# A change to a kernel

A Trainium2 kernel in raw Bass. Each change is traced through the code before it is run; then its result is given, and at the end why.

## The inputs

From the reference program:

~~~python
kernel_name = 'mk_flamingo_gated_d1_seqx_r4_f274e8'
~~~

The reference program's inputs, by name, type and shape:

~~~text
x: float32 [4, 512, 256]
ctx_1024: float32 [4, 512, 256]
g_xattn: float32 [1]
g_ffn: float32 [1]
L0_xattn_igate_kernel: float32 [768, 4]
L0_xattn_igate_bias: float32 [4]
L0_xattn_fgate_kernel: float32 [768, 4]
L0_xattn_fgate_bias: float32 [4]
L0_xattn_outnorm_scale: float32 [256]
L0_ffn_gate_w: float32 [9, 256]
L0_ffn_dyn_gate_w: float32 [8, 128, 256]
L0_ffn_dyn_up_w: float32 [8, 128, 256]
L0_ffn_dyn_down_w: float32 [8, 256, 128]
L0_ffn_sh_gate_w: float32 [1, 512, 256]
L0_ffn_sh_up_w: float32 [1, 512, 256]
L0_ffn_sh_down_w: float32 [1, 256, 512]
~~~

## The kernel

This version passes the check below. Parts that the changes do not touch are left out, as marked.

~~~python
import concourse.bass as bass
from concourse import mybir
from contextlib import ExitStack
def gated_mlstm_moe_block(nc, A, out):
    fp32, f32r, bf16, i32 = (mybir.dt.float32, mybir.dt.float32r, mybir.dt.bfloat16, mybir.dt.int32)
    ALU = mybir.AluOpType
    ACT = mybir.ActivationFunctionType
    AX = mybir.AxisListType
    P = 128
    B, SEQ, HD = 4, 512, 256
    NH, DH = 4, 64
    DA = DH + 1
    NC = SEQ // P
    NT = B * NC
    T = B * SEQ
    KH = HD // P
    E, EI = 8, 128
    SI = 512
    IC = SI // P
    CAP = 320
    EJ = 3
    EROWS = [128, 128, 64]
    NV = 5
    AHEAD = 14
    GAP = 2
    SHIFT = 4096.0
    DVE_HOT = (2, 2, 2, 3)
    HS = SEQ // 2
    GR = 3
    NG = IC * 2
    HSTATS = (9, 17, 25, 30, 33)
    HNORM = (10, 18, 26, 31, 34)
    ADDX = (11, 19, 27, 32)
# ... lines 34 to 36 left out
    ROUTE = (17, 25, 33, 38)
    CHOOSE = (18, 26, 34, 39)
    PICK = (19, 27, 35, 40)
    COUNT = (20, 28, 36, 41)
    CAPAC = (21, 29, 37, 42)
    ONEHOT = (22, 30, 38, 43)
    LISTS = (23, 31, 38, 45)
    GATEUP = (18, 26, 34, 42)
    GRATE = (1, 1, 1, 2)
    DOWN = (24, 32, 40, 47)
    DSTEP = (2, 2, 2, 1)
# ... lines 48 to 51 left out
    LAST = max(down_at[-1], act_at[-1]) + 3
    QSCALE = float(DH) ** -0.5
    NEG = -1.0e30
    ctx = ExitStack()
    with ctx:
        def sb(name, shape, dt=fp32):
            return ctx.enter_context(nc.sbuf_tensor(name, shape, dt))
        def sem(name):
            return ctx.enter_context(nc.semaphore(name))
        def bank(name):
            return ctx.enter_context(nc.psum_tensor(name, [P, 512], fp32))
        def order(h):
            return (h % 2) * 2 + h // 2
        def due(t, starts, count=1, every=1):
            return [(b, i) for b in range(B) for i in range(count) if starts[b] + i * every == t]
        def at(t, times, count):
            return [divmod(u, count) for u, when in enumerate(times) if when == t]
        def due_half(t, starts):
            return [(b, i) for b, i in due(t, starts, 2) if b < B - 1] + [(B - 1, 0)] * (starts[B - 1] == t)
        head_parts = [(b, 0, NC) for b in range(B - 1)] + [(B - 1, 0, NC // 2), (B - 1, NC // 2, NC)]
        def bc(ap, axis, n):
            ap = ap.unsqueeze(axis)
            shape = list(ap.shape)
            shape[axis] = n
            return ap.to_broadcast(shape)
# ... lines 77 to 79 left out
        qT = sb("qT", [P, KH, T])
# ... lines 81 to 116 left out
        fmin, fabs, parts, u_row, w_row, n_row, av, av_lo = (act_sh[:, i // IC, i % IC, :] for i in range(2 * IC))
        fexp, av_hi = parts, fabs.bitcast(f32r)
        sig = sb("sig", [P, GR, 2, HS])
        a_row, negm = (sig[:, r, :, :].rearrange("p w s -> p (w s)") for r in range(2))
        sig_d = sig[:, :, :, :].rearrange("p r w s -> p r (w s)")
        m_row = sb("m_row", [P, SEQ])
        dec_row = sb("dec_row", [P, NC])
# ... lines 124 to 126 left out
        u_t = sb("u_t", [P, NC, B, NH])
        w_t = sb("w_t", [P, NC, B, NH])
        n_t = sb("n_t", [P, NC, B, NH])
        dec_t = sb("dec_t", [P, B, 2, NC])
        dexp = sb("dexp", [P, 2, NH * P])
        cmat = sb("cmat", [P, 2, NH * P])
        gi_row, gf_row = dexp[:, 0, :], dexp[:, 1, :]
        cs, mld = cmat[:, 0, :], cmat[:, 1, :]
# ... lines 135 to 170 left out
        before = sb("before", [P, NC, E])
# ... lines 172 to 208 left out
        s0_ps, s1_ps, d_ps, h_ps, t_ps, g_ps, u_ps, y_ps = (
            bank(s) for s in ("s0_ps", "s1_ps", "d_ps", "h_ps", "t_ps", "g_ps", "u_ps", "y_ps"))
# ... lines 211 to 214 left out
        qt_ps = [(s0_ps, d_ps), (s1_ps, t_ps)]
        gu_ps = [g_ps, u_ps]
        def x2T_bank(b, k):
            return (s0_ps, s1_ps)[k] if b == B - 1 else t_ps
        def route_bank(b):
            return x2T_bank(b, 0)[:, 0:NC * (E + 1)].rearrange("p (c e) -> p c e", c=NC)
        near_ps = h_ps[:, 0:NH * DA].rearrange("p (h d) -> p h d", h=NH)
        csum_ps = t_ps[:, 64:64 + NC * E].rearrange("p (c e) -> p c e", c=NC)
        slots_ps = t_ps[:, 128:128 + E * EJ * NV]
        x2_dram = nc.dram_tensor("x2_rows", (T, HD), fp32, kind="Internal").ap()
        x_v = A["x"].rearrange("p (b c) h -> b p c h", c=NC)
        v_v = A["ctx"].rearrange("p (b c) (h d) -> b p (c h) d", c=NC, h=NH)
        kT_v = A["ctxT"].rearrange("(k p) (b s) -> b p k s", p=P, s=SEQ)
        x2_v = x2_dram.rearrange("(p b c) h -> b p c h", c=NC, b=B)
        out_v = out[0:T, :].rearrange("(p b c) h -> b p c h", c=NC, b=B)
# ... lines 230 to 235 left out
        pool_step, dve_step, act_step = sem("pool_step"), sem("dve_step"), sem("act_step")
# ... lines 237 to 242 left out
        gate_w_ready = sem("gate_w_ready")
        var1_ready, rstd1_ready = sem("var1_ready"), sem("rstd1_ready")
        scale1_ready, q_ready = sem("scale1_ready"), sem("q_ready")
        qT_psum, qT_act, qT_dve = sem("qT_psum"), sem("qT_act"), sem("qT_dve")
        gates_psum, gf_ready, gi_ready = sem("gates_psum"), sem("gf_ready"), sem("gi_ready")
        softplus_ready = sem("softplus_ready")
        mrow_ready, exps_ready = sem("mrow_ready"), sem("exps_ready")
        drows_ready = sem("drows_ready")
        decsel_ready = sem("decsel_ready")
        cols_psum, cols_ready = sem("cols_psum"), sem("cols_ready")
        d_psum, dexp_ready = sem("d_psum"), sem("dexp_ready")
        scores_psum = sem("scores_psum")
# ... lines 255 to 281 left out
        def _(sp):
            for b in range(B):
                sp.dma_start(xs[:, b * NC:(b + 1) * NC, :], x_v[b]).then_inc(x_in[b], 16)
                sp.dma_start(kT[:, :, b * SEQ:(b + 1) * SEQ], kT_v[b]).then_inc(k_in[b], 16)
            for b in range(B):
                sp.dma_start(v_aug[:, b * NC:(b + 1) * NC, :, 0:DH].rearrange("p c h d -> p (c h) d"),
# ... lines 288 to 307 left out
        def _(pool):
            done = [0]
            def step(ins):
                done[0] += 1
                ins.then_inc(pool_step, 1)
                pool.wait_ge(pool_step, done[0])
# ... lines 314 to 337 left out
            pool.iota(spare_row[:, :], pattern=[[0, 1]], base=T - int(SHIFT), channel_multiplier=1,
                      allow_small_or_imprecise_dtypes=True)
            pool.iota(val[:, :, 0:1], pattern=[[0, NT * E], [0, 1]], base=-int(SHIFT), channel_multiplier=NT,
                      allow_small_or_imprecise_dtypes=True)
            pool.iota(val[:, :, 1:2].rearrange("p (n e) v -> p n (e v)", e=E), pattern=[[1, NT], [0, E]],
                      base=0, channel_multiplier=0,
                      allow_small_or_imprecise_dtypes=True).then_inc(consts_ready, 1)
            def rsqrt(m, src, dst, ready, count, signal):
                pool.wait_ge(ready, count)
                pool.tensor_tensor(dst[:, 0:m], src[:, 0:m], m_half[:, 0:m], ALU.pow).then_inc(signal, 1)
            def scaled_v(n):
                b, c = divmod(n, NC)
                if n >= 2:
                    pool.wait_ge(near_psum, n - 1)
                pool.tensor_tensor(uv[:, n % 2, :, :], v_aug[:, n, :, :], bc(u_t[:, c, b, :], 2, DA),
                                   ALU.mult).then_inc(uv_ready, 1)
            def times_up(b, i):
                m = NG * b + i
                pool.wait_ge(gated_ready, m + 1)
                if b >= 2 and i == 0:
                    pool.wait_ge(y_psum, NC * (b - 1))
                pool.tensor_tensor(act_sh[:, b % 2, i % IC, (i // IC) * HS:(i // IC + 1) * HS], sig[:, m % GR, 0, :],
                                   sig[:, m % GR, 1, :], ALU.mult).then_inc(act_ready, 1)
            def add_x(b, i):
                c = slice(i * NC // 2, (i + 1) * NC // 2)
                pool.wait_ge(z_ready, 2 * b + i + 1)
                if b == 0 and i == 0:
                    pool.wait_ge(tanh_ready, 1)
                z = heads[:, b % 2, c, :, 0:DH]
                xb = xs[:, b * NC:(b + 1) * NC, :].rearrange("p c (h d) -> p c h d", h=NH)[:, c, :, :]
                step(pool.tensor_tensor(z, z, bc(out_scale[:, :].rearrange("p (h d) -> p h d", h=NH), 1, NC // 2),
                                        ALU.mult))
                pool.tensor_tensor(xb, z, xb, ALU.add).then_inc(x1_ready, 1)
            def one_hots(b, c):
                pool.wait_ge(pk_ready, b + 1)
                if b >= 1:
                    pool.wait_ge(slots_psum, b)
                for m in range(c * E, (c + 1) * E):
                    last = pool.tensor_scalar(onehot[:, m, :], iota1[:, :], pk[:, m:m + 1], None, ALU.is_equal)
                last.then_inc(onehot_pool, 1)
            for b in range(B):
                c = slice(b * NC, (b + 1) * NC)
                rsqrt(NC, var_eps[:, c], rstd[:, c], var1_ready, b + 1, rstd1_ready)
            pool.wait_ge(cols_ready, 1)
            pool.wait_ge(v_in, 16 * B)
            pool.wait_ge(ones_ready, 1)
            scaled_v(0)
            for t in range(LAST):
                if t % 2 == 1 and (t + 1) // 2 < NT:
                    scaled_v((t + 1) // 2)
                for u in at(t, act_at, NG):
                    times_up(*u)
                for p, (b, c0, c1) in enumerate(head_parts):
                    if HSTATS[p] == t:
                        g = slice(c0 * NH, c1 * NH)
                        rsqrt((c1 - c0) * NH, var_eps[:, g], rstd[:, g], hvar_ready, p + 1, hrstd_ready)
                for u in due_half(t, ADDX):
                    add_x(*u)
# ... lines 396 to 400 left out
            def gather(first, last):
                for i in range(first, min(last, E * EJ)):
                    e, j = divmod(i, EJ)
                    pool.indirect_dma_start(
                        out=rows[e][0:EROWS[j], j, :], out_offset=None, in_=x2_dram[:, :],
                        in_offset=bass.IndirectOffsetOnAxis(ap=slot_g[0:EROWS[j], i:i + 1], axis=0),
                        bounds_check=T - 1, oob_is_err=False).then_inc(gathered[e], 16)
            def scatter_add(e):
                if e == 0:
                    pool.wait_ge(slots_ready, 2)
                pool.wait_ge(ys_ready, e + 1)
                if e >= 1:
                    pool.wait_ge(added, 16 * EJ * e)
                for j in range(EJ):
                    pool.indirect_dma_start(
                        out=out[:, :], out_offset=bass.IndirectOffsetOnAxis(
                            ap=slot_s[0:EROWS[j], e * EJ + j:e * EJ + j + 1], axis=0),
                        in_=rows[e][0:EROWS[j], j, :], in_offset=None,
                        bounds_check=T + P - 1, oob_is_err=True, compute_op=ALU.add).then_inc(added, 16)
# ... lines 420 to 430 left out
        def _(act):
            done = [0]
            def step(ins):
                done[0] += 1
                ins.then_inc(act_step, 1)
                act.wait_ge(act_step, done[0])
            act.dma_start(w_gates[:, :, :], A["w_gates"]).then_inc(small_in, 16)
            act.dma_start(b_rows[:, :], A["b_rows"]).then_inc(small_in, 16)
            act.dma_start(g_pair[:, :], A["g_pair"].partition_broadcast(P)).then_inc(small_in, 16)
            act.dma_start(out_scale[:, :], A["out_scale"].partition_broadcast(P)).then_inc(small_in, 16)
            act.dma_start(w_route[:, :, :], A["w_route"]).then_inc(small_in, 16)
            for i in range(B + 2):
                if i < B:
                    act.wait_ge(scale1_ready, i + 1)
                    if i >= 2:
                        act.wait_ge(qT_psum, KH * (i - 1))
                    for c in range(NC):
                        n = i * NC + c
                        last = act.activation(normed[:, i % 2, c, :], xs[:, n, :], ACT.Identity,
                                              scale=hscale[:, n:n + 1], bias=hshift[:, n:n + 1])
                    last.then_inc(q_ready, 1)
                if 1 <= i <= B:
                    b = i - 1
                    act.wait_ge(qT_psum, KH * b + 1)
                    act.copy(qT[:, 0, b * SEQ:(b + 1) * SEQ], qt_ps[b % 2][0][:, :]).then_inc(qT_act, 1)
                if i >= 2:
                    b = i - 2
                    act.wait_ge(gates_psum, b + 1)
                    act.copy(gf_row[32 * b:32 * b + 32, :], gate_ps[b][32:64, :]).then_inc(gf_ready, 1)
            act.wait_ge(gf_ready, B)
            step(act.activation(fabs[:, :], gf_row[:, :], ACT.Abs, bias=b_rows[:, 1:2]))
            step(act.activation(fexp[:, :], fabs[:, :], ACT.Exp, scale=-1.0))
            act.activation(fabs[:, :], fexp[:, :], ACT.Ln, bias=1.0).then_inc(softplus_ready, 1)
            act.wait_ge(mrow_ready, 1)
            act.activation(n_row[:, :], mld[:, :], ACT.Exp, scale=-1.0)
            act.activation(dec_row[:, 1:NC], dec_row[:, 1:NC], ACT.Exp)
            for c in range(NC):
                s = slice(c * P, (c + 1) * P)
                if c >= 1:
                    act.activation(w_row[:, s], negm[:, s], ACT.Exp, bias=m_row[:, c * P - 1:c * P])
                last = act.activation(u_row[:, s], a_row[:, s], ACT.Exp, bias=negm[:, (c + 1) * P - 1:(c + 1) * P])
            last.then_inc(exps_ready, 1)
            act.wait_ge(parts_ready, 1)
            act.wait_ge(row_masks_ready, 1)
            act.activation(dl[:, :], parts[:, :], ACT.Identity, scale=is_a[:, :], bias=is_m[:, :])
            act.activation(dr[:, :, order(0), :], parts[:, :].rearrange("p (c s) -> p c s", c=NC), ACT.Identity,
                           scale=m_head[:, 0:1], bias=a_head[:, 0:1]).then_inc(dl_ready, 1)
            act.wait_ge(cols_psum, 1)
            for dst, src, c0 in ((u_t, s0_ps, 0), (w_t, d_ps, 1), (n_t, h_ps, 0)):
                act.copy(dst[:, c0:NC, :, :],
                         src[:, :].rearrange("p (c b r) -> p c b r", c=NC, b=B)[:, c0:NC, :, 0:NH])
            act.copy(dec_t[:, :, :, :].rearrange("p b a c -> p (b a c)"), y_ps[:, 0:B * 2 * NC]).then_inc(cols_ready, 1)
            act.wait_ge(small_in, 16 * 5)
            act.activation(tanh_g[:, :], g_pair[:, :], ACT.Tanh).then_inc(tanh_ready, 1)
            def decay(n):
                act.wait_ge(d_psum, n + 1)
                if n >= 2:
                    act.wait_ge(c_ready, n - 1)
                act.activation(dexp[:, n % 2, :], d_ps[:, :], ACT.Exp).then_inc(dexp_ready, 1)
            def norm_heads(b, i):
                hb = heads[:, b % 2, :, :, :].rearrange("p c h d -> p (c h) d")
                act.wait_ge(hscale_ready, b + 1)
                for g in range(i * NC * NH // 2, (i + 1) * NC * NH // 2):
                    last = act.activation(hb[:, g, 0:DH], hb[:, g, 0:DH], ACT.Identity, scale=hscale[:, g:g + 1],
                                          bias=hshift[:, g:g + 1])
                last.then_inc(z_ready, 1)
            def norm_rows(b):
                act.wait_ge(scale2_ready, b + 1)
                if b >= 2:
                    act.wait_ge(x2_stored[b - 2], 16)
                    act.wait_ge(x2T_psum, KH * (b - 1))
                for c in range(NC):
                    last = act.activation(normed[:, b % 2, c, :], xs[:, b * NC + c, :], ACT.Identity,
                                          scale=scale2[:, c:c + 1], bias=shift2[:, c:c + 1])
                last.then_inc(x2_ready, 1)
            def copy_x2T(b, k):
                act.wait_ge(x2T_psum, KH * b + k + 1)
                act.copy(x2T[:, k, b * SEQ:(b + 1) * SEQ], x2T_bank(b, k)[:, :]).then_inc(x2T_ready, 1)
            def copy_route(b):
                act.wait_ge(route_psum, b + 1)
                if b >= 2:
                    act.wait_ge(t9_ready, b - 1)
                act.copy(logit[:, b % 2, :, :], route_bank(b)).then_inc(route_read, 1)
            def gate_sigmoid(b, i):
                m = NG * b + i
                act.wait_ge(gu_psum, m + 1)
                if m >= GR:
                    act.wait_ge(act_ready, m - GR + 1)
                act.activation(sig[:, m % GR, 0, :], gu_ps[m % 2][:, 0:HS], ACT.Tanh, scale=0.5)
                act.copy(sig[:, m % GR, 1, :], gu_ps[m % 2][:, HS:2 * HS]).then_inc(sig_ready, 1)
            for t in range(LAST):
                if t % 2 == 0 and t // 2 < NT:
                    decay(t // 2)
                for u in at(t, act_at, NG):
# ... lines 525 to 534 left out
                for b, _ in due(t, CHOOSE):
                    act.wait_ge(lsh_ready, b + 1)
                    act.activation(ex[:, :, :], lsh[:, :, :], ACT.Exp).then_inc(ex_ready, 1)
                for b, _ in due(t, CAPAC):
                    act.wait_ge(t9_ready, b + 1)
                    act.activation(e9[:, :, :], t9[:, :, :], ACT.Exp).then_inc(e9_ready, 1)
            def copy_xgT(e):
                act.wait_ge(xgT_psum, e + 1)
                if e >= 2:
                    act.wait_ge(du_psum, e - 1)
                act.copy(xgT[:, e % 2, 0, :], s0_ps[:, 0:CAP])
                act.copy(xgT[:, e % 2, 1, :], d_ps[:, 0:CAP]).then_inc(xgT_ready, 1)
            def weigh(e):
                act.wait_ge(dy_psum, e + 1)
                for j in range(EJ):
                    src = y_ps[:, j * HD:(j + 1) * HD] if j < 2 else t_ps[0:EROWS[2], 0:HD]
                    last = act.activation(rows[e][0:EROWS[j], j, :], src, ACT.Copy,
                                          scale=slot_w[0:EROWS[j], e * EJ + j:e * EJ + j + 1])
                last.then_inc(ys_ready, 1)
            for e in range(E + 1):
                if e < E:
                    copy_xgT(e)
                    act.wait_ge(dg_psum, e + 1)
                    if e >= 2:
                        act.wait_ge(dact_ready, e - 1)
                    act.activation(sig_d[:, e % 2, 0:CAP], g_ps[:, 0:CAP], ACT.Tanh, scale=0.5).then_inc(dsig_ready, 1)
                if e >= 1:
                    weigh(e - 1)
        @block.tensor
        def _(pe):
            pe.wait_ge(consts_ready, 1)
            def gates_k(b):
                pe.wait_ge(k_in[b], 16)
                for m in range(KH):
                    pe.matmul(gate_ps[b][0:64, :], w_rows[:, KH + m, :, :, :].rearrange("p q j h -> p (q j h)"),
                              kT[:, m, b * SEQ:(b + 1) * SEQ], start=(m == 0), stop=False)
            def gates_q(b):
                pe.wait_ge(qT_act, b + 1)
                pe.wait_ge(qT_dve, b + 1)
                for m in range(KH):
                    last = pe.matmul(gate_ps[b][0:64, :], w_rows[:, m, :, :, :].rearrange("p q j h -> p (q j h)"),
                                     qT[:, m, b * SEQ:(b + 1) * SEQ], start=False, stop=(m == KH - 1))
                last.then_inc(gates_psum, 1)
            for b in range(B):
                pe.wait_ge(q_ready, b + 1)
                if b >= 2:
                    pe.wait_ge(qT_act, b - 1)
                    pe.wait_ge(qT_dve, b - 1)
                for k, dst in enumerate(qt_ps[b % 2]):
                    for c in range(NC):
                        last = pe.transpose(dst[:, c * P:(c + 1) * P], normed[:, b % 2, c, k * P:(k + 1) * P],
                                            ident[:, :])
                    last.then_inc(qT_psum, 1)
                if b == 0:
                    pe.wait_ge(gate_w_ready, 1)
                gates_k(b)
                if b >= 1:
                    gates_q(b - 1)
            gates_q(B - 1)
            pe.wait_ge(exps_ready, 1)
            for row, dst, c0 in ((u_row, s0_ps, 0), (w_row, d_ps, 1), (n_row, h_ps, 0)):
                for c in range(c0, NC):
                    pe.transpose(dst[:, c * P:(c + 1) * P], row[:, c * P:(c + 1) * P], ident[:, :])
            pe.wait_ge(decsel_ready, 1)
            pe.matmul(y_ps[:, 0:B * 2 * NC], par_sel[:, :], dec_sel[:, :, :, :].rearrange("p b a c -> p (b a c)"),
                      start=True, stop=True).then_inc(cols_psum, 1)
            pe.wait_ge(drows_ready, 1)
            pe.wait_ge(dl_ready, 1)
            pe.wait_ge(cols_ready, 1)
            pe.wait_ge(v_in, 16 * B)
            pe.wait_ge(ones_ready, 1)
            def scores(n):
                b, c = divmod(n, NC)
                tok = slice(n * P, (n + 1) * P)
                r = slice(32 * b, 32 * b + 32)
                if n >= 1:
                    pe.wait_ge(dexp_ready, n)
                pe.matmul(d_ps[:, :], dl[r, c * P:(c + 1) * P], dr[r, c, :, :].rearrange("p h s -> p (h s)"),
                          start=True, stop=False)
                pe.matmul(d_ps[:, :], ident_b[:, :], causal_b[:, :, :].rearrange("p h s -> p (h s)"),
                          start=False, stop=True).then_inc(d_psum, 1)
                if n >= 1:
                    pe.wait_ge(far_ready, n)
                for h in range(NH):
                    g = slice(DH * (h % 2), DH * (h % 2) + DH)
                    i = h // 2
                    last = pe.matmul(qk_ps[h % 2][:, i * P:(i + 1) * P], kT[g, i, tok], qT[g, i, tok],
                                     start=True, stop=True)
                if c > 0:
                    pe.wait_ge(state_ready, n)
                    for i in range(2):
                        last = pe.matmul(far_ps[i], qT[:, i, tok], state[:, (n - 1) % 2, i, :], start=True, stop=True)
                last.then_inc(scores_psum, 1)
            def near(n):
                if n >= 0:
                    pe.wait_ge(c_ready, n + 1)
# ... lines 631 to 633 left out
                for h in range(NH if n >= 0 else 0):
                    last = pe.matmul(near_ps[:, h, :], cmat[:, n % 2, order(h) * P:(order(h) + 1) * P],
                                     v_aug[:, n, h, :], start=True, stop=True)
                if n + 1 < NT:
                    pe.wait_ge(uv_ready, n + 2)
                    for h in range(NH):
                        g = slice(DH * (h % 2), DH * (h % 2) + DH)
                        last = pe.matmul(kv_ps[g, h // 2, :], v_aug[:, n + 1, h, 0:DH], uv[:, (n + 1) % 2, h, :],
                                         start=True, stop=True)
                last.then_inc(near_psum, 1)
            def transpose_x2(b, k):
                pe.wait_ge(x2_ready, b + 1)
                if b == B - 1:
                    pe.wait_ge(far_ready, NT)
                elif k >= 1:
                    pe.wait_ge(x2T_ready, KH * b + k)
                elif b >= 1:
                    pe.wait_ge(slots_read, b)
                for c in range(NC):
                    last = pe.transpose(x2T_bank(b, k)[:, c * P:(c + 1) * P], normed[:, b % 2, c, k * P:(k + 1) * P],
                                        ident[:, :])
                last.then_inc(x2T_psum, 1)
            def route(b):
                pe.wait_ge(x2T_ready, KH * (b + 1))
                for c in range(NC):
                    s = slice((b * NC + c) * P, (b * NC + c + 1) * P)
                    for k in range(KH):
                        last = pe.matmul(route_bank(b)[:, c, :], x2T[:, k, s], w_route[:, k, :],
                                         start=(k == 0), stop=(k == KH - 1))
                last.then_inc(route_psum, 1)
            def count(b):
                pe.wait_ge(valid_ready, b + 1)
                pe.wait_ge(route_read, b + 1)
                if b >= 1:
                    pe.wait_ge(slots_read, b)
                pe.matmul(csum_ps, ones_b[:, :], bc(carry_b[:, :], 1, NC), start=True, stop=False)
                for k in range(1, NC):
                    pe.matmul(csum_ps[:, k:NC, :], ones_b[:, :], valid_b[:, 0:NC - k, :], start=False, stop=False)
                pe.matmul(csum_ps, tri_b[:, :], valid_b[:, :, :], start=False, stop=True).then_inc(csum_psum, 1)
            def list_slots(b):
                pe.wait_ge(onehot_ready, sum(DVE_HOT[:b + 1]))
                pe.wait_ge(onehot_pool, NC * (b + 1) - sum(DVE_HOT[:b + 1]))
                pe.wait_ge(val_ready, EJ * (b + 1))
                pe.wait_ge(csum_read, b + 1)
                for e in range(E):
                    for c in range(NC):
                        m = c * E + e
                        last = pe.matmul(slots_ps[:, e * EJ * NV:(e + 1) * EJ * NV], onehot[:, m, :],
                                         val_j[:, m, :, :].rearrange("p j v -> p (j v)"),
                                         start=(c == 0), stop=(c == NC - 1))
                last.then_inc(slots_psum, 1)
            def gate_up(b, i):
                m = NG * b + i
                s = slice(b * SEQ + (i // IC) * HS, b * SEQ + (i // IC + 1) * HS)
                w_i = slice((i % IC) * P, (i % IC + 1) * P)
                pe.wait_ge(x2T_ready, KH * (b + 1))
                if m == 0:
# ... lines 691 to 698 left out
            def down(b, c):
                pe.wait_ge(act_ready, NG * b + IC * (c // (NC // 2) + 1))
                if b * NC + c >= 1:
                    pe.wait_ge(o_ready, b * NC + c)
                for i in range(IC):
                    last = pe.matmul(y_ps[:, 0:HD], act_sh[:, b % 2, i, c * P:(c + 1) * P], wd_sh[:, i, :],
                                     start=(i == 0), stop=(i == IC - 1))
                last.then_inc(y_psum, 1)
            for t in range(LAST):
                n = t // 2
                if t % 2 == 0 and n < NT:
                    scores(n)
                if t % 2 == 1 and n <= NT:
                    near(n - 1)
                for u in at(t, gate_up_at, NG):
# ... lines 714 to 724 left out
            def spread(e):
                pe.wait_ge(gathered[e], 16 * EJ)
                if e >= 1:
                    pe.wait_ge(xgT_ready, e)
                for k, dst in ((0, s0_ps), (1, d_ps)):
                    for t in range(EJ):
                        m = EROWS[t]
                        last = pe.transpose(dst[:, t * P:t * P + m], rows[e][0:m, t, k * P:(k + 1) * P],
                                            ident[0:m, 0:m])
                last.then_inc(xgT_psum, 1)
            def expert_gate_up(e):
                pe.wait_ge(xgT_ready, e + 1)
                if e >= 1:
                    pe.wait_ge(dact_ready, e)
                for w, dst, signal in ((0, g_ps, dg_psum), (1, u_ps, du_psum)):
                    for k in range(KH):
                        last = pe.matmul(dst[:, 0:CAP], wgu_dyn[:, w, e, k, :], xgT[:, e % 2, k, :],
                                         start=(k == 0), stop=(k == KH - 1))
                    last.then_inc(signal, 1)
            def expert_down(e):
                pe.wait_ge(dact_ready, e + 1)
                if e >= 1:
                    pe.wait_ge(ys_ready, e)
                for t in range(EJ):
                    m = EROWS[t]
                    dst = y_ps[:, t * HD:(t + 1) * HD] if t < 2 else t_ps[0:m, 0:HD]
                    last = pe.matmul(dst, act_d[:, e % 2, t * P:t * P + m], wd_dyn[:, e, :], start=True, stop=True)
                last.then_inc(dy_psum, 1)
            pe.wait_ge(w_dyn_in, 32)
            pe.wait_ge(gated_ready, NG * B)
            pe.wait_ge(o_ready, NT)
            pe.wait_ge(slots_read, B)
            spread(0)
# ... lines 758 to 763 left out
        def _(dve):
            done = [0]
            def step(ins):
                done[0] += 1
                ins.then_inc(dve_step, 1)
                dve.wait_ge(dve_step, done[0])
            def count(ins):
                done[0] += 1
                ins.then_inc(dve_step, 1)
                return done[0]
            stats_done = [0]
            def variance(m, width, eps, mean=mean):
                dve.tensor_tensor(st_s[:, 0:m], st[:, 0:m, 1], st[:, 0:m, 4], ALU.add)
                dve.tensor_tensor(st_v[:, 0:m], st[:, 0:m, 2], st[:, 0:m, 5], ALU.add)
                step(dve.tensor_tensor(st_d[:, 0:m], st[:, 0:m, 1], st[:, 0:m, 4], ALU.subtract))
                dve.tensor_scalar(mean[:, 0:m], st_s[:, 0:m], 0.5, None, ALU.mult)
                dve.tensor_scalar(st_v[:, 0:m], st_v[:, 0:m], 1.0 / width, eps, ALU.mult, ALU.add)
                step(dve.scalar_tensor_tensor(out=st_d2[:, 0:m], in0=st_d[:, 0:m], scalar=0.25, in1=st_d[:, 0:m],
                                              op0=ALU.mult, op1=ALU.mult))
# ... lines 783 to 786 left out
            def gate_weights():
                dve.wait_ge(small_in, 16 * 5)
                for m in range(KH):
                    for q in range(2):
                        wq, wk, wv = (bc(w_gates[:, m + KH * i, q * NH:(q + 1) * NH], 1, 8) for i in range(3))
                        dve.tensor_copy(w_rows[:, m, q, :, :], wq)
                        last = dve.tensor_tensor(w_rows[:, KH + m, q, :, :], wk, wv, ALU.add)
                last.then_inc(gate_w_ready, 1)
            def row_masks():
                dve.wait_ge(consts_ready, 1)
                dve.tensor_reduce(head_of[:, :], row_of[:, :, :], AX.X, ALU.add)
                dve.tensor_reduce(pair_row[:, :, :].rearrange("p b a -> p (b a)"),
                                  row_of[:, :, :].rearrange("p (a r) (b j) -> p b j a r", a=2, j=8)[:, :, 0, :, :],
                                  AX.X, ALU.add)
                step(dve.tensor_reduce(rep_of[:, :], row_of[:, :, :].rearrange("p h (b j) -> p j b h", j=8), AX.XY, ALU.add))
                dve.tensor_tensor(is_a[:, :], rep_of[:, 0:1], rep_of[:, 1:2], ALU.add)
                dve.tensor_tensor(is_m[:, :], rep_of[:, 2:3], rep_of[:, 3:4], ALU.add)
                dve.tensor_tensor(is_hi[:, :], rep_of[:, 0:1], rep_of[:, 2:3], ALU.add)
                dve.tensor_tensor(is_lo[:, :], rep_of[:, 1:2], rep_of[:, 3:4], ALU.add)
                step(dve.tensor_tensor(parity[:, :], head_of[:, 0:2], head_of[:, 2:4], ALU.add))
                for a in range(2):
                    dve.tensor_copy(par_sel[:, a * DH:(a + 1) * DH], parity[:, a:a + 1].to_broadcast([P, DH]))
                dve.tensor_tensor(hi_less_lo[:, :], is_hi[:, :], is_lo[:, :], ALU.subtract)
                dve.tensor_tensor(m_head[:, :], head_of[:, :], is_m[:, :].to_broadcast([P, NH]), ALU.mult)
                dve.tensor_tensor(a_head[:, :], head_of[:, :], is_a[:, :].to_broadcast([P, NH]), ALU.mult).then_inc(
                    row_masks_ready, 1)
            for i in range(B + 2):
                if i < B:
                    dve.wait_ge(x_in[i], 16)
                    for c in range(NC):
                        last = dve.bn_stats(st[:, c, :], xs[:, i * NC + c, :])
                    step(last)
                    cols = slice(i * NC, (i + 1) * NC)
                    variance(NC, HD, 1e-5, mean[:, cols])
                    dve.tensor_tensor(var_eps[:, cols], st_v[:, 0:NC], st_d2[:, 0:NC], ALU.add).then_inc(var1_ready, 1)
                if 1 <= i <= B:
                    b = i - 1
                    cols = slice(b * NC, (b + 1) * NC)
                    dve.wait_ge(rstd1_ready, b + 1)
                    dve.tensor_copy(hscale[:, cols], rstd[:, cols])
                    dve.scalar_tensor_tensor(out=hshift[:, cols], in0=mean[:, cols], scalar=-1.0, in1=rstd[:, cols],
                                             op0=ALU.mult, op1=ALU.mult).then_inc(scale1_ready, 1)
                if i == 1:
                    gate_weights()
                    row_masks()
                if i >= 2:
                    b = i - 2
                    dve.wait_ge(qT_psum, KH * b + 2)
                    dve.tensor_copy(qT[:, 1, b * SEQ:(b + 1) * SEQ], qt_ps[b % 2][1][:, :]).then_inc(qT_dve, 1)
            for b in range(B):
                dve.wait_ge(gf_ready, b + 1)
                dve.tensor_copy(gi_row[32 * b:32 * b + 32, :], gate_ps[b][0:32, :]).then_inc(gi_ready, 1)
            dve.wait_ge(gi_ready, B)
            step(dve.tensor_scalar(fmin[:, :], gf_row[:, :], b_rows[:, 1:2], 0.0, ALU.add, ALU.min))
            dve.wait_ge(softplus_ready, 1)
            step(dve.tensor_tensor(fmin[:, :], fmin[:, :], fabs[:, :], ALU.subtract))
            step(dve.tensor_tensor_scan(cs[:, :], ones_row[:, :], fmin[:, :], 0.0, ALU.mult, ALU.add))
            step(dve.scalar_tensor_tensor(out=a_row[:, :], in0=gi_row[:, :], scalar=b_rows[:, 0:1], in1=cs[:, :],
                                          op0=ALU.add, op1=ALU.subtract))
            step(dve.tensor_tensor_scan(m_row[:, :], ones_row[:, :], a_row[:, :], -3.0e38, ALU.mult, ALU.max))
            dve.tensor_tensor(dec_row[:, 1:NC], m_row[:, P - 1:(NC - 1) * P:P], m_row[:, 2 * P - 1:NC * P:P],
                              ALU.subtract)
            dve.tensor_tensor(mld[:, :], cs[:, :], m_row[:, :], ALU.add)
            dve.tensor_scalar(negm[:, :], m_row[:, :], -1.0, None, ALU.mult).then_inc(mrow_ready, 1)
            dve.wait_ge(mrow_ready, 1)
            step(dve.tensor_scalar(av[:, :], a_row[:, :], is_a[:, :], None, ALU.mult))
            step(dve.scalar_tensor_tensor(out=av[:, :], in0=negm[:, :], scalar=is_m[:, :], in1=av[:, :],
                                          op0=ALU.mult, op1=ALU.add))
            dve.tensor_copy(av_hi[:, :], av[:, :])
            step(dve.tensor_scalar(av_lo[:, :], av[:, :], is_lo[:, :], None, ALU.mult))
            dve.scalar_tensor_tensor(out=parts[:, :], in0=av_hi[:, :].bitcast(fp32), scalar=hi_less_lo[:, :],
                                     in1=av_lo[:, :], op0=ALU.mult, op1=ALU.add).then_inc(parts_ready, 1)
            dve.wait_ge(exps_ready, 1)
            dve.tensor_tensor(dec_sel[:, :, :, 1:NC].rearrange("p b a c -> p (b a) c"),
                              bc(pair_row[:, :, :].rearrange("p b a -> p (b a)"), 2, NC - 1),
                              bc(dec_row[:, 1:NC], 1, 2 * B), ALU.mult).then_inc(decsel_ready, 1)
            dve.wait_ge(parts_ready, 1)
            for h in range(1, NH):
                last = dve.tensor_scalar(dr[:, :, order(h), :], parts[:, :].rearrange("p (c s) -> p c s", c=NC),
                                         m_head[:, h:h + 1], a_head[:, h:h + 1], ALU.mult, ALU.add)
            last.then_inc(drows_ready, 1)
            dve.wait_ge(tanh_ready, 1)
            dve.tensor_scalar(half_gf[:, :], tanh_g[:, 1:2], 0.5, None, ALU.mult)
            step(dve.tensor_scalar(out_scale[:, :], out_scale[:, :], tanh_g[:, 0:1], None, ALU.mult))
            def decay_scores(n):
                b, c = divmod(n, NC)
                dve.wait_ge(scores_psum, n + 1)
                dve.wait_ge(dexp_ready, n + 1)
                if n >= 2:
                    dve.wait_ge(near_psum, n)
                for a in range(2):
                    m = slice(a * 2 * P, (a + 1) * 2 * P)
                    last = dve.scalar_tensor_tensor(out=cmat[:, n % 2, m], in0=qk_ps[a], scalar=QSCALE,
                                                    in1=dexp[:, n % 2, m], op0=ALU.mult, op1=ALU.mult)
                last.then_inc(c_ready, 1)
                if c > 0:
                    for i in range(2):
                        last = dve.tensor_tensor(far[:, n % 2, 2 * i:2 * i + 2, :],
                                                 far_ps[i].rearrange("p (h d) -> p h d", h=2),
                                                 bc(w_t[:, c, b, 2 * i:2 * i + 2], 2, DA), ALU.mult)
                    last.then_inc(far_ready, 1)
                else:
                    dve.memset(far[:, n % 2, :, :], 0.0).then_inc(far_ready, 1)
            def new_state(n):
                b, c = divmod(n, NC)
                dve.wait_ge(near_psum, n + 1)
                if n == 0:
                    dve.wait_ge(spare_zero, 16)
                if n >= 2:
                    dve.wait_ge(scores_psum, n)
                if c == 0 or c == NC - 1:
                    for a in range(2):
                        g, d = slice(DH * a, DH * a + DH), slice(DA * a, DA * a + DA)
                        last = dve.tensor_copy(state[g, n % 2, :, d], kv_ps[g, :, :])
                    last.then_inc(state_ready, 1)
                else:
                    dve.wait_ge(state_ready, n)
                    for i in range(2):
                        for a in range(2):
                            g, d = slice(DH * a, DH * a + DH), slice(DA * a, DA * a + DA)
                            last = dve.scalar_tensor_tensor(
                                out=state[g, n % 2, i, d], in0=state[g, (n - 1) % 2, i, d],
                                scalar=dec_t[g, b, i, c:c + 1], in1=kv_ps[g, i, :], op0=ALU.mult, op1=ALU.add)
                    last.then_inc(state_ready, 1)
            def join(n):
                b, c = divmod(n, NC)
                dve.wait_ge(near_psum, n + 2)
                dve.wait_ge(far_ready, n + 1)
                if b >= 2 and c == 0:
                    dve.wait_ge(x1_ready, 2 * (b - 1))
                dve.scalar_tensor_tensor(
                    out=heads[:, b % 2, c, :, :].rearrange("p h d -> p (h d)"),
                    in0=far[:, n % 2, :, :].rearrange("p h d -> p (h d)"), scalar=QSCALE,
                    in1=h_ps[:, 0:NH * DA], op0=ALU.mult, op1=ALU.add).then_inc(heads_ready, 1)
                dve.wait_ge(heads_ready, n + 1)
                for h in range(NH):
                    last = dve.bn_stats(st_h[:, c * NH + h, :], heads[:, b % 2, c, h, 0:DH])
                stats_done[0] = count(last)
            def head_stats(p, b, c0, c1):
                g = slice(c0 * NH, c1 * NH)
                hb = heads[:, b % 2, :, :, :].rearrange("p c h d -> p (c h) d")[:, g, :]
                ch = "p (c h) -> p c h"
# ... lines 929 to 933 left out
                a_max = count(dve.tensor_tensor(den[:, g].rearrange(ch, h=NH), den[:, g].rearrange(ch, h=NH),
                                                n_t[:, c0:c1, b, :], ALU.max))
                difs = count(dve.tensor_tensor(st_d[:, g], st_h[:, g, 1], st_h[:, g, 4], ALU.subtract))
                m2 = count(dve.tensor_tensor(st_v[:, g], st_h[:, g, 2], st_h[:, g, 5], ALU.add))
# ... lines 938 to 951 left out
                dve.tensor_scalar(var_eps[:, g], st_v[:, g], 1e-6, None, ALU.add).then_inc(hvar_ready, 1)
            def head_norm(p, b, c0, c1):
                g = slice(c0 * NH, c1 * NH)
                dve.wait_ge(hrstd_ready, p + 1)
                if b >= 1:
# ... lines 957 to 964 left out
                hb = heads[:, b % 2, :, :, :].rearrange("p c h d -> p (c h) d")
                for i in range(c0 * NH, c1 * NH):
                    last = dve.tensor_scalar(hb[:, i, 0:DH], hb[:, i, 0:DH], hscale[:, i:i + 1], hshift[:, i:i + 1],
                                             ALU.mult, ALU.add)
                step(last)
                z = heads[:, b % 2, c0:c1, :, 0:DH]
                xb = xs[:, b * NC + c0:b * NC + c1, :].rearrange("p c (h d) -> p c h d", h=NH)
                step(dve.tensor_tensor(z, z, bc(out_scale[:, :].rearrange("p (h d) -> p h d", h=NH), 1, c1 - c0),
                                       ALU.mult))
                dve.tensor_tensor(xb, z, xb, ALU.add).then_inc(x1_ready, 1)
            def norm2_stats(b):
                dve.wait_ge(x1_ready, 2 * (b + 1))
                for c in range(NC):
                    last = dve.bn_stats(st[:, c, :], xs[:, b * NC + c, :])
                step(last)
                variance(NC, HD, 1e-5, mean2)
                dve.tensor_tensor(var2[:, :], st_v[:, 0:NC], st_d2[:, 0:NC], ALU.add).then_inc(var2_ready, 1)
# ... lines 982 to 1095 left out
            def weights(b):
# ... lines 1097 to 1101 left out
                dve.wait_ge(dve_step, inverse)
                scale = count(dve.tensor_scalar(rsum[:, :], rsum[:, :], half_gf[:, :], None, ALU.mult))
                kept = count(dve.tensor_tensor(rw[:, :, :], rw[:, :, :], kf, ALU.mult))
                dve.wait_ge(dve_step, scale)
                step(dve.tensor_tensor(sdyn[:, :], sdyn[:, :], rsum[:, :], ALU.mult))
                step(dve.tensor_tensor(rw[:, :, :], rw[:, :, :], bc(sdyn[:, :], 2, E), ALU.mult))
# ... lines 1108 to 1118 left out
                for j in range(EJ):
                    dve.scalar_tensor_tensor(out=val_j[:, :, j, :], in0=bc(tile_j[:, :], 2, NV), scalar=float(j),
                                             in1=vb, op0=ALU.is_equal,
                                             op1=ALU.mult).then_inc(val_ready, 1)
            def one_hots(b, c):
                m = slice(c * E, (c + 1) * E)
                dve.tensor_tensor(onehot[:, m, :], bc(iota1[:, :], 1, E), bc(pk[:, m], 2, P),
                                  ALU.is_equal).then_inc(onehot_ready, 1)
            def add_slots(b):
                dve.wait_ge(slots_psum, b + 1)
                sf = slots[:, :, :, :].rearrange("p e j v -> p (e j v)")
                dve.tensor_tensor(sf, sf, slots_ps, ALU.add).then_inc(slots_read, 1)
                dve.wait_ge(slots_read, b + 1)
            def gated(b, i):
                m = NG * b + i
                dve.wait_ge(sig_ready, m + 1)
                dve.scalar_tensor_tensor(out=sig[:, m % GR, 0, :], in0=sig[:, m % GR, 0, :], scalar=1.0,
                                         in1=gu_ps[m % 2][:, 0:HS], op0=ALU.add, op1=ALU.mult).then_inc(gated_ready, 1)
            def shared_out(b, c):
                n = b * NC + c
                dve.wait_ge(y_psum, n + 1)
                dve.scalar_tensor_tensor(out=xs[:, n, :], in0=y_ps[:, 0:HD], scalar=w_shared[:, n:n + 1],
                                         in1=xs[:, n, :], op0=ALU.mult, op1=ALU.add).then_inc(o_ready, 1)
            for t in range(LAST):
                n = t // 2
                if t % 2 == 0 and n < NT:
                    decay_scores(n)
                if t % 2 == 1 and 1 <= n <= NT:
                    join(n - 1)
                if t % 2 == 1 and n < NT:
                    new_state(n)
                for u in at(t, act_at, NG):
                    gated(*u)
                for u in at(t - 1, down_at, NC):
                    shared_out(*u)
                for p, part in enumerate(head_parts):
                    if HSTATS[p] == t:
                        head_stats(p, *part)
                for p, part in enumerate(head_parts):
                    if HNORM[p] == t:
                        head_norm(p, *part)
                for b, _ in due(t, STATS2):
                    norm2_stats(b)
                for b, _ in due(t, NORM2):
                    norm2(b)
                for b, _ in due(t, CHOOSE):
                    choose(b)
                for b, _ in due(t, PICK):
                    pick(b)
                for b, _ in due(t, CAPAC):
                    capacity(b)
                    weights(b)
                for b, _ in due(t, ONEHOT):
                    for c in range(DVE_HOT[b]):
                        one_hots(b, c)
                for b, _ in due(t, LISTS):
                    add_slots(b)
                if t == LISTS[B - 1]:
# ... lines 1177 to 1184 left out
            for e in range(E):
                dve.wait_ge(dsig_ready, e + 1)
                step(dve.scalar_tensor_tensor(out=sig_d[:, e % 2, 0:CAP], in0=sig_d[:, e % 2, 0:CAP], scalar=1.0,
                                              in1=g_ps[:, 0:CAP], op0=ALU.add, op1=ALU.mult))
                dve.wait_ge(du_psum, e + 1)
                if e >= 2:
                    dve.wait_ge(dy_psum, e - 1)
                dve.tensor_tensor(act_d[:, e % 2, :], sig_d[:, e % 2, 0:CAP], u_ps[:, 0:CAP],
                                  ALU.mult).then_inc(dact_ready, 1)
def kernel(**inputs):
# ... lines 1195 to 1198 left out
    P, KH = 128, 2
    def lay(t):
        return np.ascontiguousarray(t)
# ... lines 1202 to 1206 left out
    laid = {
# ... lines 1208 to 1216 left out
        "b_rows": lay(np.tile(np.stack([a["L0_xattn_igate_bias"], a["L0_xattn_fgate_bias"]], axis=1), (32, 1))),
# ... lines 1218 to 1222 left out
    aps = {k: nc.dram_tensor(f"in_{k}", v.shape, fp32, kind="ExternalInput").ap() for k, v in laid.items()}
    out = nc.dram_tensor("out_rows", (2048 + P, 256), fp32, kind="ExternalOutput").ap()
# ... lines 1225 to 1228 left out
~~~

## The check

Each version is built for the chip and then run in the instruction-level simulator with its race detector on. The run must end, and the outputs must be finite and agree with the reference within bounds. A version can fail by a data race, a semaphore race, a deadlock, NaN or inf, wrong values, a read of memory that it has not written, or a refusal by the build. The simulator fills memory that was never written with NaN and refuses most reads of bytes that still belong to an earlier tile.

## Change 1, to the kernel above

~~~diff
--- before.py
+++ after.py
@@ -462,21 +462,23 @@
             step(act.activation(fexp[:, :], fabs[:, :], ACT.Exp, scale=-1.0))
             act.activation(fabs[:, :], fexp[:, :], ACT.Ln, bias=1.0).then_inc(softplus_ready, 1)
             act.wait_ge(mrow_ready, 1)
-            act.activation(n_row[:, :], mld[:, :], ACT.Exp, scale=-1.0)
-            act.activation(dec_row[:, 1:NC], dec_row[:, 1:NC], ACT.Exp)
+            tile = [slice(c * P, (c + 1) * P) for c in range(NC)]
             for c in range(NC):
-                s = slice(c * P, (c + 1) * P)
-                if c >= 1:
-                    act.activation(w_row[:, s], negm[:, s], ACT.Exp, bias=m_row[:, c * P - 1:c * P])
-                last = act.activation(u_row[:, s], a_row[:, s], ACT.Exp, bias=negm[:, (c + 1) * P - 1:(c + 1) * P])
+                last = act.activation(u_row[:, tile[c]], a_row[:, tile[c]], ACT.Exp,
+                                      bias=negm[:, (c + 1) * P - 1:(c + 1) * P])
             last.then_inc(exps_ready, 1)
+            for c in range(1, NC):
+                last = act.activation(w_row[:, tile[c]], negm[:, tile[c]], ACT.Exp, bias=m_row[:, c * P - 1:c * P])
+            last.then_inc(exps_ready, 1)
+            act.activation(dec_row[:, 1:NC], dec_row[:, 1:NC], ACT.Exp).then_inc(exps_ready, 1)
+            act.activation(n_row[:, :], mld[:, :], ACT.Exp, scale=-1.0).then_inc(exps_ready, 1)
             act.wait_ge(parts_ready, 1)
             act.wait_ge(row_masks_ready, 1)
             act.activation(dl[:, :], parts[:, :], ACT.Identity, scale=is_a[:, :], bias=is_m[:, :])
             act.activation(dr[:, :, order(0), :], parts[:, :].rearrange("p (c s) -> p c s", c=NC), ACT.Identity,
                            scale=m_head[:, 0:1], bias=a_head[:, 0:1]).then_inc(dl_ready, 1)
             act.wait_ge(cols_psum, 1)
-            for dst, src, c0 in ((u_t, s0_ps, 0), (w_t, d_ps, 1), (n_t, h_ps, 0)):
+            for dst, src, c0 in ((u_t, t_ps, 0), (w_t, g_ps, 1), (n_t, u_ps, 0)):
                 act.copy(dst[:, c0:NC, :, :],
                          src[:, :].rearrange("p (c b r) -> p c b r", c=NC, b=B)[:, c0:NC, :, 0:NH])
             act.copy(dec_t[:, :, :, :].rearrange("p b a c -> p (b a c)"), y_ps[:, 0:B * 2 * NC]).then_inc(cols_ready, 1)
@@ -591,8 +593,8 @@
                 if b >= 1:
                     gates_q(b - 1)
             gates_q(B - 1)
-            pe.wait_ge(exps_ready, 1)
-            for row, dst, c0 in ((u_row, s0_ps, 0), (w_row, d_ps, 1), (n_row, h_ps, 0)):
+            for i, (row, dst, c0) in enumerate(((u_row, t_ps, 0), (w_row, g_ps, 1), (n_row, u_ps, 0))):
+                pe.wait_ge(exps_ready, (1, 2, 4)[i])
                 for c in range(c0, NC):
                     pe.transpose(dst[:, c * P:(c + 1) * P], row[:, c * P:(c + 1) * P], ident[:, :])
             pe.wait_ge(decsel_ready, 1)
@@ -600,7 +602,6 @@
                       start=True, stop=True).then_inc(cols_psum, 1)
             pe.wait_ge(drows_ready, 1)
             pe.wait_ge(dl_ready, 1)
-            pe.wait_ge(cols_ready, 1)
             pe.wait_ge(v_in, 16 * B)
             pe.wait_ge(ones_ready, 1)
             def scores(n):
@@ -819,24 +820,27 @@
                     cols = slice(i * NC, (i + 1) * NC)
                     variance(NC, HD, 1e-5, mean[:, cols])
                     dve.tensor_tensor(var_eps[:, cols], st_v[:, 0:NC], st_d2[:, 0:NC], ALU.add).then_inc(var1_ready, 1)
-                if 1 <= i <= B:
-                    b = i - 1
-                    cols = slice(b * NC, (b + 1) * NC)
-                    dve.wait_ge(rstd1_ready, b + 1)
+                if i == 2:
+                    row_masks()
+                if i >= 3:
+                    b = i - 3
+                    dve.wait_ge(qT_psum, KH * b + 2)
+                    dve.tensor_copy(qT[:, 1, b * SEQ:(b + 1) * SEQ], qt_ps[b % 2][1][:, :]).then_inc(qT_dve, 1)
+                if i < B:
+                    dve.wait_ge(rstd1_ready, i + 1)
                     dve.tensor_copy(hscale[:, cols], rstd[:, cols])
                     dve.scalar_tensor_tensor(out=hshift[:, cols], in0=mean[:, cols], scalar=-1.0, in1=rstd[:, cols],
                                              op0=ALU.mult, op1=ALU.mult).then_inc(scale1_ready, 1)
                 if i == 1:
                     gate_weights()
-                    row_masks()
-                if i >= 2:
-                    b = i - 2
-                    dve.wait_ge(qT_psum, KH * b + 2)
-                    dve.tensor_copy(qT[:, 1, b * SEQ:(b + 1) * SEQ], qt_ps[b % 2][1][:, :]).then_inc(qT_dve, 1)
+            for b in range(B - 1, B):
+                dve.wait_ge(qT_psum, KH * b + 2)
+                dve.tensor_copy(qT[:, 1, b * SEQ:(b + 1) * SEQ], qt_ps[b % 2][1][:, :]).then_inc(qT_dve, 1)
             for b in range(B):
-                dve.wait_ge(gf_ready, b + 1)
+                dve.wait_ge(gates_psum, b + 1)
                 dve.tensor_copy(gi_row[32 * b:32 * b + 32, :], gate_ps[b][0:32, :]).then_inc(gi_ready, 1)
             dve.wait_ge(gi_ready, B)
+            dve.wait_ge(gf_ready, B)
             step(dve.tensor_scalar(fmin[:, :], gf_row[:, :], b_rows[:, 1:2], 0.0, ALU.add, ALU.min))
             dve.wait_ge(softplus_ready, 1)
             step(dve.tensor_tensor(fmin[:, :], fmin[:, :], fabs[:, :], ALU.subtract))
@@ -856,7 +860,7 @@
             step(dve.tensor_scalar(av_lo[:, :], av[:, :], is_lo[:, :], None, ALU.mult))
             dve.scalar_tensor_tensor(out=parts[:, :], in0=av_hi[:, :].bitcast(fp32), scalar=hi_less_lo[:, :],
                                      in1=av_lo[:, :], op0=ALU.mult, op1=ALU.add).then_inc(parts_ready, 1)
-            dve.wait_ge(exps_ready, 1)
+            dve.wait_ge(exps_ready, 3)
             dve.tensor_tensor(dec_sel[:, :, :, 1:NC].rearrange("p b a c -> p (b a) c"),
                               bc(pair_row[:, :, :].rearrange("p b a -> p (b a)"), 2, NC - 1),
                               bc(dec_row[:, 1:NC], 1, 2 * B), ALU.mult).then_inc(decsel_ready, 1)
@@ -1143,10 +1147,10 @@
                 n = t // 2
                 if t % 2 == 0 and n < NT:
                     decay_scores(n)
+                if t % 2 == 1 and n < NT:
+                    new_state(n)
                 if t % 2 == 1 and 1 <= n <= NT:
                     join(n - 1)
-                if t % 2 == 1 and n < NT:
-                    new_state(n)
                 for u in at(t, act_at, NG):
                     gated(*u)
                 for u in at(t - 1, down_at, NC):
~~~

### Trace

1. The hunks, in order.
 - ACT exps: one `exps_ready` increment becomes four, in the order u_row, w_row, dec_row, n_row. The buffers are act_sh aliases, sig aliases, m_row, dec_row and cmat.
 - ACT column copies: sources s0/d/h become t_ps/g_ps/u_ps.
 - PE: the transposes move to those banks, with waits 1, 2, 4.
 - PE: `pe.wait_ge(cols_ready, 1)` is removed before scores.
 - DVE first loop: hscale/hshift of batch i is made in trip i, the qT copies in trips 3 to 5 plus a tail, and row_masks in trip 2. The gi copies wait on `gates_psum`, with a `gf_ready` wait after them.
 - DVE dec_sel waits for `exps_ready` 3.
 - DVE main loop: new_state(n) goes before join(n-1).

2. Exps. Does each count mean what its reader needs? Only ACT increments, and ScalarE is strict FIFO.
 - 1 follows all four u pieces, 2 the three w pieces, 3 dec_row, 4 n_row.
 - PE reads u_row at 1, w_row at 2, n_row at 4. DVE reads dec_row at 3. The total is 4, so every threshold is reachable.
 - The inputs a_row, negm, m_row, mld and dec_row all precede `mrow_ready`, which ACT waits for first.
 - `tile` has four slices of 128, and w uses c = 1..3, where `m_row[:, c * P - 1:c * P]` exists.

 n_row now reads mld (cmat half 1) last. DVE first overwrites cmat in decay_scores(0), behind `dve.wait_ge(dexp_ready, n + 1)`, and ACT signals that after n_row. No early overwrite.

3. Banks of the transposes. Are t_ps, g_ps and u_ps free?
 - t_ps is `qt_ps[1][1]`, last read by DVE for b=3. PE passed `pe.wait_ge(qT_dve, b + 1)` with b=3 in `gates_q(B - 1)`, so that read has ended.
 - The definition of gate_ps is left out. Whatever it names, its ACT reads precede `gf_ready` 4 and its DVE reads precede `gi_ready` 4. DVE waits for both before the work that ends in `mrow_ready`, and `exps_ready` 1 comes after that.

 ACT reads within columns 0:512 of t_ps and u_ps and 128:512 of g_ps, which the transposes wrote, after `cols_psum`, which PE posts after every transpose. Matmuls complete in program order, so one increment covers them.

4. The removed cols_ready wait. PE may start scores(0) while ACT still copies t_ps, g_ps, u_ps and y_ps. What does scores(0) write? d_ps and `qk_ps[h % 2]`; c = 0 skips the far matmuls.
 - d_ps is no longer a copy source. Its last reader was the qT copy of b=2, covered by `qT_dve`.
 - The qk_ps line is left out. Later use is suggestive: g/u serve gate_up, t serves x2T and slots, y serves down, h serves near, all while scores continue. The last batch takes s0/s1 only after `far_ready` NT. That points to s0/s1, whose old readers PE waited out through `qT_act`.

 PE's next writer is near(-1), which waits `uv_ready` 1, and Pool made that after `pool.wait_ge(cols_ready, 1)`.

 Did other readers lean on the removed wait? DVE reads w_t in decay_scores(1), after `dexp_ready` 2, posted by ACT behind the copies. dec_t is read after near_psum, which follows uv_ready. n_t is read by head_stats, far later on the same DVE queue. Pool's u_t reads have their own wait. Later writes to t/g/u come after x2_ready or x2T_ready, again behind ACT's copies. All of these stay ordered.

5. The DVE first loop, by trips. Is `cols` right? It is set in the first `if i < B` of the same trip and used in the second.
 - Trip 0: bn_stats, variance, var_eps → `var1_ready` 1. Pool returns `rstd1_ready` 1, and hscale and hshift give `scale1_ready` 1. mean was written before the stepped st_d2 instruction, so hshift reads finished bytes.
 - Trip 1: the same, then gate_weights → `gate_w_ready`. PE needs that at b=0, and nothing in DVE trips 0 to 2 waits on PE.
 - Trip 2: row_masks waits `consts_ready`, which Pool posts before its rsqrt loop. Then scale1 3.
 - Trip 3: qT of b=0 waits `qT_psum` 2, then scale1 4.
 - Trips 4 and 5: b=1 and 2. The tail does b=3. Total qT_dve is 4.

 Is there a cycle? PE at b=1 ends in gates_q(0), needing qT_dve 1 from DVE trip 3, which needs only qT_psum 2, Pool and loads. ACT trip 2 waits gates_psum 1, satisfied by that; ACT trip 3 needs scale1 4, after the same trip-3 copy. PE b=2 needs q_ready 3, from ACT trip 2 before its gates wait. PE b=3 needs q_ready 4 and qT_dve 2. DVE trip 4 needs qT_psum 4, from PE b=1. No cycle. PE's rewrite of qt_ps still waits on `qT_act` and `qT_dve`.

6. The gi copies. DVE may now read `gate_ps[b][0:32, :]` while ACT reads `gate_ps[b][32:64, :]`: one bank, two engines at once. Is it a collision? The Trainium skill's PSUM page says a collision needs the same bank and the same 32-partition quadrant; different quadrants of one bank ran clean. Here they are quadrants 0 and 1. PE has finished that bank by `gates_psum` b+1. The destinations are different halves of dexp. fmin reads gf_row, and `dve.wait_ge(gf_ready, B)` was added before it. This closes on the quadrants.

7. new_state before join. At t = 2n+1 both wait near_psum n+1: new_state(n) reads kv_ps, join(n-1) reads h_ps. Neither reads what the other writes. new_state's other waits are scores_psum n, its own state_ready n, and spare_zero; none depends on join(n-1). For n=0 there is no join; at n=16 only join runs. join's numbering through `count` is untouched, since new_state never calls step or count.

 What about PE? near(n), two ticks later, rewrites h_ps. Formerly `state_ready` n+1 implied join(n-1) done; now only `heads_ready` n does. Which one near(n) waits on is in near's left-out lines. The printed `c_ready` n+1 comes from decay_scores(n), before join(n-1), so it never covered this read. join posts `heads_ready` directly on its h_ps read, a semaphore that fits such a wait; if so, the swap is harmless. If near leaned only on state_ready, h_ps would race. This stays open.

 scores(n+1) released earlier by state_ready touches state, d_ps, qk and far_ps, not `far` in SBUF. decay_scores(n+1), which rewrites cmat, still follows join on the DVE queue.

8. Weighing. Counts, aliases, banks and the prologue's wait graph all close on printed lines. The riskiest new access is PE's rewrite of h_ps against the delayed join read, closed only if near waits on `heads_ready`. Next is the shared gate bank, closed by separate quadrants. No certain fault is visible, so the forecast is a pass, with a data race on h_ps the main alternative.

Verdict before the run: it passes the check (chance of passing: 77 in 100).

### Result

The version passed the check.

## Why change 1 passed

A near version failed with a data race:

~~~text
RaceCondition: Single-core race (core 0)
READ(dexp) without proper synchronization with prior op WRITE(dexp) which is Activation instruction #28, but this READ is only synchronized with Activation instructions through #27.
Prior Instruction I-560 : ACT TensorCopy wait:S[gates_psum]>=3 out=[dt.float32@dexp_set+66048:[[1024, 32], [1, 512]]] in=[dt.float32@y_ps_set+16384:[[512, 32], [1, 512]]]  update:S[gf_ready]++1
[cut]
~~~

From that version to this one:

~~~diff
--- before.py
+++ after.py
@@ -841,4 +841,5 @@
                 dve.tensor_copy(gi_row[32 * b:32 * b + 32, :], gate_ps[b][0:32, :]).then_inc(gi_ready, 1)
             dve.wait_ge(gi_ready, B)
+            dve.wait_ge(gf_ready, B)
             step(dve.tensor_scalar(fmin[:, :], gf_row[:, :], b_rows[:, 1:2], 0.0, ALU.add, ALU.min))
             dve.wait_ge(softplus_ready, 1)
~~~

The easiest place to break was the handover of `gf_row`. ACT fills it with four copies, each posting `gf_ready`, and DVE reads all of it in the `fmin` instruction. The passing kernel protected that read in the gi loop through `dve.wait_ge(gf_ready, b + 1)`. The change replaces that wait with `dve.wait_ge(gates_psum, b + 1)`, which is posted by PE and does not cover ACT's last two copies into `gf_row` (b=2 and b=3). `dve.wait_ge(gi_ready, B)` covers only DVE's own copies.

The added `dve.wait_ge(gf_ready, B)` restores the order. Without that line, the message names ACT's copy I-560, which waits `gates_psum` >= 3 and writes `gf_row` for b=2. The reader is only synchronized through #27. That fits the code: `gates_psum` 4 follows `qT_act` 4, and ACT issues the qT copy of b=3 just before the gf copy of b=2. The message does not print the reading instruction; `fmin` is the likely one.

The deciding rule comes from the code and the message: a reader on another engine needs a wait from which the writer's completion follows. The gate bank itself is safe because DVE reads partitions 0 to 31 and ACT 32 to 63. The Trainium skill's PSUM page measures different quadrants of one bank as clean.

On a chip. No chip run of this version is shown, and a pass in the simulator leaves that open.

The trace in hindsight. The forecast was right. Step 6 decided it: it saw that gi no longer waits for ACT's copies and named the added `gf_ready` wait before `fmin`, the very line the near version lacks. No hazard was judged wrongly, but step 8 says too much when it closes the banks on printed lines: step 4 guessed the banks of `qk_ps`, whose definition is left out. Step 7 left open whether near waits on `heads_ready`. The pass settles both for the simulator: no race on those banks or on `h_ps` was reported. The lines themselves remain unseen.

To carry over. When a wait on one engine's copies is swapped for a wait on their common producer, list every later reader of those copies and check that each still has a wait from which the copies' completion follows.
